# A change to a kernel

A Trainium2 kernel in raw Bass. Each change is traced through the code before it is run; then its result is given, and at the end why.

## The inputs

From the reference program:

~~~python
kernel_name = 'mk_seq_preln_d1_jaxref_r8_251525'
_drawn_inputs = setup_inputs
def setup_inputs(seed: int=0):
    np.random.seed(seed)
    _w = jnp.asarray
    def _L0_attn_setup():
        import jax, jax.numpy as jnp
        import numpy as np
        B, S, IN_DIM, D_MODEL, NUM_HEADS = (4, 256, 128, 128, 16)
        HEAD_DIM = D_MODEL // NUM_HEADS
        CAUSAL = True
        NEG = -9000000000000000.0
        def _xavier(key, shape):
            fan_out, fan_in = shape
            limit = (6.0 / (fan_in + fan_out)) ** 0.5
            return jax.random.uniform(key, shape, jnp.float32, -limit, limit)
        key = jax.random.key(seed)
        ks = jax.random.split(key, 5)
        x = jax.random.normal(ks[0], (B, S, IN_DIM), jnp.float32)
        Wq = _xavier(ks[1], (D_MODEL, IN_DIM))
        Wk = _xavier(ks[2], (D_MODEL, IN_DIM))
        Wv = _xavier(ks[3], (D_MODEL, IN_DIM))
        Wo = _xavier(ks[4], (D_MODEL, D_MODEL))
        bq = jnp.zeros((D_MODEL,), jnp.float32)
        bk = jnp.zeros((D_MODEL,), jnp.float32)
        bv = jnp.zeros((D_MODEL,), jnp.float32)
        bo = jnp.zeros((D_MODEL,), jnp.float32)
        return {'x': x, 'Wq': Wq, 'bq': bq, 'Wk': Wk, 'bk': bk, 'Wv': Wv, 'bv': bv, 'Wo': Wo, 'bo': bo}
    _L0_attn_in = _L0_attn_setup()
    def _L0_ffn_setup():
        import jax, jax.numpy as jnp
        import numpy as np
        B, S, H, I, E = (2, 512, 128, 64, 8)
        key = jax.random.key(seed)
        ks = jax.random.split(key, 5)
        scale_h = 1.0 / np.sqrt(H)
        scale_i = 1.0 / np.sqrt(I)
        return {'hidden_states': jax.random.normal(ks[0], (B, S, H), dtype=jnp.float32), 'gate_w': jax.random.normal(ks[1], (E, H), dtype=jnp.float32) * scale_h, 'w_gate': jax.random.normal(ks[2], (E, I, H), dtype=jnp.float32) * scale_h, 'w_up': jax.random.normal(ks[3], (E, I, H), dtype=jnp.float32) * scale_h, 'w_down': jax.random.normal(ks[4], (E, H, I), dtype=jnp.float32) * scale_i}
    _L0_ffn_in = _L0_ffn_setup()
    _d = {'L0_attn_x': _L0_attn_in['x'], 'L0_attn_Wq': _L0_attn_in['Wq'], 'L0_attn_bq': _L0_attn_in['bq'], 'L0_attn_Wk': _L0_attn_in['Wk'], 'L0_attn_bk': _L0_attn_in['bk'], 'L0_attn_Wv': _L0_attn_in['Wv'], 'L0_attn_bv': _L0_attn_in['bv'], 'L0_attn_Wo': _L0_attn_in['Wo'], 'L0_attn_bo': _L0_attn_in['bo'], 'L0_ffn_gate_w': _L0_ffn_in['gate_w'], 'L0_ffn_w_gate': _L0_ffn_in['w_gate'], 'L0_ffn_w_up': _L0_ffn_in['w_up'], 'L0_ffn_w_down': _L0_ffn_in['w_down']}
    _x0 = _d['L0_attn_x']
    _d['L0_attn_x'] = jax.random.normal(jax.random.fold_in(jax.random.key(seed), 1), (4, 1024, 128), dtype=_x0.dtype)
    del _x0
    return _d
def setup_inputs(seed=0):
    import zlib
    import numpy as np
    out = dict(_drawn_inputs(seed))
    spreads = {'L0_attn_bq': (0.0, 0.1),
     'L0_attn_bk': (0.0, 0.1),
     'L0_attn_bv': (0.0, 0.1),
     'L0_attn_bo': (0.0, 0.1)}
    factors = {}
    for name, (base, spread) in spreads.items():
        noise = np.random.default_rng([zlib.crc32(name.encode()), seed]).standard_normal(out[name].shape)
        drawn = base * np.exp(spread * noise) if base else spread * noise
        out[name] = jnp.asarray(drawn.astype(out[name].dtype))
    for name, factor in factors.items():
        out[name] = (out[name] * factor).astype(out[name].dtype)
    return out
~~~

## The kernel

This version passes the check below.

~~~python
import concourse.bass as bass
from concourse import mybir
from contextlib import ExitStack
FP32 = mybir.dt.float32
BF16 = mybir.dt.bfloat16
ALU = mybir.AluOpType
ACT = mybir.ActivationFunctionType
AX = mybir.AxisListType
P = 128
BATCH, SEQ, DIM = 4, 1024, 128
HEADS, HD = 16, 8
EXPERTS, INNER = 8, 64
PAIRS = EXPERTS // 2
HALF = 512
TPH = HALF // P
TILES = BATCH * SEQ // P
STEPS = BATCH * SEQ // HALF
GH = 4
UNITS = BATCH * HEADS // GH
UPB = UNITS // BATCH
PART_ROWS = ((0, 3), (3, 2), (5, 1))
ROWS = 6 * HD
ROWS_M = ROWS + 3
INV_COLS = HEADS * SEQ // P
EPS = 1e-5
SCALE = float(HD) ** -0.5
MASKED = -1e30
LOWEST = -3e38
SLOTS = [(c, j, max(0, P * j - HALF * c), HALF - max(0, P * j - HALF * c))
         for c in range(2) for j in range(TPH * (c + 1))]
DIAG = [i for i, (c, j, _, _) in enumerate(SLOTS) if j >= TPH * c]
LAST = {c: max(i for i, s in enumerate(SLOTS) if s[0] == c) for c in range(2)}
LOADS = [(i, rg, s, 1) for i, sl in enumerate(SLOTS) if sl[3] > HALF // 2 for s in range(2) for rg in range(2)]
LOADS += [(i, rg, 0, 2) for i, sl in enumerate(SLOTS) if sl[3] <= HALF // 2 for rg in range(2)]
LOADS.sort(key=lambda l: (l[0], l[2], l[1]))
NL = len(LOADS)
SLOT_LOADS = [[n for n, l in enumerate(LOADS) if l[0] == i] for i in range(len(SLOTS))]
PIECES = []
PIECES.append((P, 0, [(qt, s, P * qt, True) for qt in (0, 4) for s in range(2)]))
PIECES.append((2 * P, 0, [(1, s, 0, True) for s in range(2)]))
PIECES.append((P, 0, [(qt, s, P * qt, True) for qt in (2, 6) for s in range(2)]))
PIECES.append((2 * P, 1, [(2, s, 0, False) for s in range(2)]))
PIECES += [(HALF, 0, [(3, s, 0, True)]) for s in range(2)]
NC0 = len(PIECES)
PIECES.append((2 * P, 0, [(5, s, HALF, True) for s in range(2)]))
PIECES.append((2 * P, 1, [(6, s, HALF, False) for s in range(2)]))
PIECES += [(HALF, 0, [(7, s, HALF, True)]) for s in range(2)]
PIECES += [(HALF, 2, [(qt, s, 0, False)]) for qt in range(4, 8) for s in range(2)]
NP = len(PIECES)
ORDER = "PSPSSVSSPSVSSaVPSSSPVPSSSPSVSPSSVSPSSVPSSPVSSPVbSSSPVPSSPSVSPSSSSPSPSVSS"
LATE = 3
NB = 4
def unit_order(u):
    out = []
    seen = {"S": 0, "V": 0, "P": 0}
    for letter in ORDER:
        n = seen.get(letter, 0)
        seen[letter] = n + 1
        if letter == "S":
            out.append(("load", u, n))
        elif letter == "V":
            if n >= LATE:
                out.append(("values", u, n - LATE))
            elif u:
                out.append(("values", u - 1, len(SLOTS) - LATE + n))
        elif letter == "a":
            out.append(("turn", u, 1))
        elif u + 1 < UNITS:
            out.append(("piece", u + 1, n) if letter == "P" else ("turn", u + 1, 0))
    assert seen["S"] == NL and seen["V"] == len(SLOTS) and seen["P"] == NP
    if u == UNITS - 1:
        out += [("values", u, len(SLOTS) - LATE + n) for n in range(LATE)]
    return out
LEAD = [("piece", 0, n) for n in range(NP)]
LEAD.insert(NC0 + 3, ("turn", 0, 0))
ORDERS = [unit_order(u) for u in range(UNITS)]
USES = [e for e in LEAD + [e for o in ORDERS for e in o] if e[0] in ("piece", "turn")]
USE = {e: r for r, e in enumerate(USES)}
def slot_at(u, i):
    return u * len(SLOTS) + i
def load_at(u, n):
    return u * NL + n
def slot_loaded(u, i):
    return load_at(u, SLOT_LOADS[i][-1]) + 1
def diag_at(u, i):
    return u * len(DIAG) + DIAG.index(i) + 1
def layer_kernel(nc, x, wq_t, wk_t, wv_t, wo_t, bq, bk, bv, bo, gate_t, wg_t, wu_t, wd_t, out):
    split = nc.dram_tensor("split_parts", (2, 3, UNITS, HD, GH * SEQ), BF16, kind="Internal").ap()
    inverse = nc.dram_tensor("inverse_sums", (UNITS * GH, SEQ), FP32, kind="Internal").ap()
    sums = nc.dram_tensor("value_sums", (UNITS, GH, HD + 1, SEQ), FP32, kind="Internal").ap()
    x_tiles = x.rearrange("b (n p) f -> p (b n) f", p=P)
    out_tiles = out.rearrange("b (n p) f -> p (b n) f", p=P)
    ctx = ExitStack()
    with ctx:
        def sb(name, shape, dt=FP32):
            return ctx.enter_context(nc.sbuf_tensor(name, shape, dt))
        def sem(name):
            return ctx.enter_context(nc.semaphore(name))
        w_qkv = sb("w_qkv", [P, 3, DIM])
        w_o = sb("w_o", [P, DIM])
        w_gate = sb("w_gate", [P, EXPERTS])
        w_g = sb("w_g", [P, EXPERTS * INNER])
        w_u = sb("w_u", [P, EXPERTS * INNER])
        w_d = sb("w_d", [P, PAIRS, DIM])
        b_qk = sb("b_qk", [P, 2])
        b_v = sb("b_v", [P, 1])
        b_o = sb("b_o", [P, DIM])
        ident = sb("ident", [P, P])
        ident_b = sb("ident_b", [P, P], BF16)
        pick = sb("pick", [P, 2, P], BF16)
        shade = sb("shade", [P, 2, P], BF16)
        shut = sb("shut", [EXPERTS, EXPERTS * INNER], BF16)
        ramp = sb("ramp", [P, TPH, EXPERTS])
        minus_half = sb("minus_half", [P, TPH])
        x_sb = sb("x_sb", [P, TILES, DIM])
        v_all = sb("v_all", [P, BATCH, SEQ // P, UPB * GH, HD + 1])
        stats = sb("stats", [P, 2, TPH, 6])
        moments = sb("moments", [P, 2, TPH, 2])
        spread = sb("spread", [P, 2, TPH])
        rstd = sb("rstd", [P, 2, TPH])
        xn = sb("xn", [P, 2, TPH, DIM])
        xn_t = sb("xn_t", [P, 2, HALF])
        qk = sb("qk", [P, 2, 2, HALF])
        rest = sb("rest", [P, 2, 2, HALF])
        part = sb("part", [P, 2, 2, 3, HALF], BF16)
        q_rows = sb("q_rows", [P, 3, 2, SEQ], BF16)
        k_rows = sb("k_rows", [P, 3, 2, SEQ], BF16)
        prob = sb("prob", [P, NB, GH, HALF])
        top_p = sb("top_p", [P, 3, SEQ // P, GH])
        top = sb("top", [P, 2, TPH, GH])
        top_rest = sb("top_rest", [P, 2, TPH, GH])
        top_part = sb("top_part", [P, 2, TPH, 2, 3, 2], BF16)
        top_rows = sb("top_rows", [12, 2, HALF], BF16)
        sum_sb = sb("sum_sb", [P, 2, HALF])
        numer, denom = qk[:, 0, :, :], qk[:, 1, :, :]
        attn = rest[:, 0, :, :]
        inv = sb("inv", [P, BATCH, INV_COLS])
        best = sb("best", [P, 2, TPH])
        hit = sb("hit", [P, 2, TPH, EXPERTS])
        first = sb("first", [P, 2, TPH])
        refused = sb("refused", [P, 2, TPH, EXPERTS], BF16)
        refused_t = sb("refused_t", [EXPERTS, HALF], BF16)
        weight = sb("weight", [P, 2, TPH])
        xs = sb("xs", [P, 2, TPH, DIM])
        xs_t = sb("xs_t", [P, 2, HALF])
        hidden, silu = prob[:, 0, :, :], prob[:, 1, 0:2, :]
        y = sb("y", [P, 2, TPH, DIM])
        ps = ctx.enter_context(nc.psum_tensor("ps", [P, 8, HALF], FP32))
        BANK_V = 3
        BANK_PROJ, BANK_TURN, BANK_ROUTE, BANK_GATE, BANK_UP, BANK_DOWN = 5, 6, 7, (0, 1), (2, 4), 3
        def pair_banks(r):
            return slice(4 + 2 * (r % 2), 6 + 2 * (r % 2))
        def pair_of(name):
            return [sem(name + "_0"), sem(name + "_1")]
        weights_in = sem("weights_in")
        bias_in = sem("bias_in")
        bv_wide_set = sem("bv_wide_set")
        bias_mm = sem("bias_mm")
        bias_set = sem("bias_set")
        qkv_in = sem("qkv_in")
        x_in = [sem(f"x_in_{n}") for n in range(STEPS)]
        k_rows_set = sem("k_rows_set")
        const_set = sem("const_set")
        v_ones_set = sem("v_ones_set")
        top_low_set = sem("top_low_set")
        bank_v_set = sem("bank_v_set")
        moments_set = pair_of("moments_set")
        rstd_set = pair_of("rstd_set")
        xn_set = pair_of("xn_set")
        turned = pair_of("turned")
        xn_t_set = pair_of("xn_t_set")
        qk_mm = pair_of("qk_mm")
        v_mm = pair_of("v_mm")
        qk_set = pair_of("qk_set")
        part2_set = pair_of("part2_set")
        part3_set = pair_of("part3_set")
        v_set = pair_of("v_set")
        split_out = pair_of("split_out")
        dve_chain = sem("dve_chain")
        pool_chain = sem("pool_chain")
        rows_in = [sem(f"rows_in_{k}") for k in range(3)]
        top_in = [[sem(f"top_in_{k}_{c}") for c in range(2)] for k in range(3)]
        load_mm = sem("load_mm")
        exp_done = sem("exp_done")
        diag_done = sem("diag_done")
        values_mm = sem("values_mm")
        sum_set = sem("sum_set")
        sum_out = pair_of("sum_out")
        use_mm = sem("use_mm")
        use_free = sem("use_free")
        top_set = sem("top_set")
        top_part_set = sem("top_part_set")
        bo_added = sem("bo_added")
        attn_in = pair_of("attn_in")
        sums_in = sem("sums_in")
        inv_set = sem("inv_set")
        inv_out = sem("inv_out")
        attn_set = sem("attn_set")
        proj_mm = sem("proj_mm")
        moments3 = sem("moments3")
        rstd3 = sem("rstd3")
        xn3 = sem("xn3")
        xn_turned = sem("xn_turned")
        xn_t3 = sem("xn_t3")
        logit_mm = sem("logit_mm")
        best_set = sem("best_set")
        tanh_set = sem("tanh_set")
        refused_set = sem("refused_set")
        refused_turned = sem("refused_turned")
        refused_t_set = sem("refused_t_set")
        xs_set = sem("xs_set")
        xs_turned = sem("xs_turned")
        xs_t_set = sem("xs_t_set")
        gate_mm = sem("gate_mm")
        up_mm = sem("up_mm")
        silu_set = sem("silu_set")
        hidden_set = sem("hidden_set")
        down_mm = sem("down_mm")
        y_set = sem("y_set")
        y_out = pair_of("y_out")
        def hold(eng, s, value):
            if value > 0:
                eng.wait_ge(s, value)
        class Chain:
            def __init__(self, eng, s):
                self.eng, self.s, self.n = eng, s, 0
            def link(self, ins):
                self.n += 1
                ins.then_inc(self.s, 1)
                self.eng.wait_ge(self.s, self.n)
        FRONT = (4, 7, 8)
        block = ctx.enter_context(nc.Block())
        @block.sync
        def _(sp):
            def load_x(n):
                sp.dma_start(x_sb[:, n * TPH:(n + 1) * TPH, :],
                             x_tiles[:, n * TPH:(n + 1) * TPH, :]).then_inc(x_in[n], 16)
            load_x(0)
            for dst, src in ((w_qkv[:, 0, :], wq_t), (w_qkv[:, 1, :], wk_t), (w_qkv[:, 2, :], wv_t),
                             (b_qk[:, 0:1], bq), (b_qk[:, 1:2], bk)):
                sp.dma_start(dst, src).then_inc(qkv_in, 16)
            for dst, src in ((b_v[:], bv), (w_o[:], wo_t), (b_o[:], bo.to_broadcast((P, DIM)))):
                sp.dma_start(dst, src).then_inc(bias_in, 16)
            for n in range(1, STEPS):
                load_x(n)
            def send_parts(b, h):
                sp.wait_ge(part3_set[h], b + 1)
                sp.dma_start(split[:, :, b * UPB:(b + 1) * UPB, :, :]
                             .rearrange("s n u d (g t) -> (u d g) (s n) t", g=GH)
                             [:, :, h * HALF:(h + 1) * HALF],
                             part[:, h, :, :, :].rearrange("p s n t -> p (s n) t")
                             ).then_inc(split_out[h], 16)
            def load_rows(u):
                k = u % 3
                for rg in range(2):
                    heads = slice(2 * rg * SEQ, (2 * rg + 2) * SEQ)
                    for first_row, n in PART_ROWS:
                        q_part = {3: 0, 2: 1, 1: 2}[n]
                        rows = slice(64 * rg + first_row * HD, 64 * rg + (first_row + n) * HD)
                        sp.dma_start(q_rows[rows, k, :, :].rearrange("p s t -> p (s t)"),
                                     split[0, q_part:q_part + 1, u, :, heads].to_broadcast((n, HD, 2 * SEQ))
                                     ).then_inc(rows_in[k], 16)
                        sp.dma_start(k_rows[rows, k, :, :].rearrange("p s t -> p (s t)"),
                                     split[1, 0:n, u, :, heads]).then_inc(rows_in[k], 16)
            def send_top(u, c):
                k = u % 3
                sp.wait_ge(use_free, USE["turn", u, c] + 1)
                for rg in range(2):
                    sp.dma_start(q_rows[64 * rg + ROWS:64 * rg + ROWS_M, k, :, c * HALF:(c + 1) * HALF],
                                 top_rows[6 * rg:6 * rg + 6, c, :]).then_inc(top_in[k][c], 16)
            def send_sums(u, c):
                sp.wait_ge(sum_set, 2 * u + c + 1)
                for g in range(GH):
                    sp.dma_start(sums[u, g, :, c * HALF:(c + 1) * HALF],
                                 sum_sb[32 * g:32 * g + HD + 1, c, :]).then_inc(sum_out[c], 16)
            for b in range(BATCH - 1):
                for h in range(2):
                    send_parts(b, h)
            for h in range(2):
                sp.wait_ge(split_out[h], 16)
            sp.wait_ge(k_rows_set, 1)
            load_rows(0)
            for h in range(2):
                send_parts(BATCH - 1, h)
            load_rows(1)
            for dst, src in ((w_gate[:], gate_t), (w_g[:], wg_t), (w_u[:], wu_t),
                             (w_d[:], wd_t.rearrange("(q r) f -> r q f", q=PAIRS))):
                sp.dma_start(dst, src).then_inc(weights_in, 16)
            for h in range(2):
                sp.wait_ge(split_out[h], 16 * BATCH)
            send_top(0, 0)
            def step(u, between=None):
                send_top(u, 1)
                if between:
                    between()
                if u + 2 < UNITS:
                    hold(sp, load_mm, load_at(u, 0))
                    load_rows(u + 2)
                send_sums(u, 0)
                if u + 1 < UNITS:
                    send_top(u + 1, 0)
                send_sums(u, 1)
            def load_sums(b):
                sp.dma_start(inv[:, b, :], sums[b * UPB:(b + 1) * UPB, :, HD, :]
                             .rearrange("u g (c t) -> (u g) c t", t=INV_COLS)).then_inc(sums_in, 16)
            def store_inverse(b):
                sp.dma_start(inverse[b * HEADS:(b + 1) * HEADS, :]
                             .rearrange("h (c t) -> h c t", t=INV_COLS), inv[:, b, :]).then_inc(inv_out, 16)
            def load_attn(b, h):
                tokens = slice(h * HALF, (h + 1) * HALF)
                sp.dma_start(numer[:, h, :], sums[b * UPB:(b + 1) * UPB, :, 0:HD, tokens]
                             .rearrange("u g d t -> (u g) d t")).then_inc(attn_in[h], 16)
                sp.dma_start(denom[:, h, :], inverse[b * HEADS:(b + 1) * HEADS, None, tokens]
                             .to_broadcast((HEADS, HD, HALF))).then_inc(attn_in[h], 16)
            def first_attn():
                sp.wait_ge(inv_out, 16)
                load_attn(0, 0)
                load_attn(0, 1)
                for b in range(1, BATCH - 1):
                    store_inverse(b)
            for u in range(UNITS - 1):
                step(u)
                if u == UNITS - 3:
                    for c in range(2):
                        sp.wait_ge(sum_out[c], 64 * UPB * (BATCH - 1))
                    for b in range(BATCH - 1):
                        load_sums(b)
            sp.wait_ge(inv_set, 1)
            store_inverse(0)
            step(UNITS - 1, first_attn)
            for c in range(2):
                sp.wait_ge(sum_out[c], 64 * UNITS)
            load_sums(BATCH - 1)
            def store(b, h):
                sp.wait_ge(y_set, b * 2 + h + 1)
                sp.dma_start(out_tiles[:, b * (2 * TPH) + h * TPH:b * (2 * TPH) + (h + 1) * TPH, :],
                             y[:, h, :, :]).then_inc(y_out[h], 16)
            def reload(b):
                for h in range(2):
                    sp.wait_ge(attn_set, b * 2 + h + 1)
                    load_attn(b + 1, h)
                    store(b, h)
            sp.wait_ge(inv_out, 16 * (BATCH - 1))
            reload(0)
            sp.wait_ge(inv_set, 2)
            store_inverse(BATCH - 1)
            sp.wait_ge(inv_out, 16 * BATCH)
            for b in range(1, BATCH - 1):
                reload(b)
            for h in range(2):
                store(BATCH - 1, h)
            for h in range(2):
                sp.wait_ge(y_out[h], 16 * BATCH)
        @block.gpsimd
        def _(pool):
            chain = Chain(pool, pool_chain)
            g = nc.gpsimd
            chain.link(g.memset(ident[:], 0.0))
            chain.link(g.affine_select(out=ident[:], in_=ident[:], pattern=[[-1, P]], base=0,
                                       channel_multiplier=1, compare_op=ALU.not_equal, fill=1.0))
            g.tensor_copy(ident_b[:], ident[:]).then_inc(const_set, 1)
            g.memset(minus_half[:], -0.5).then_inc(const_set, 1)
            for e in range(EXPERTS):
                last = g.memset(ramp[:, :, e:e + 1], float(EXPERTS - e))
            last.then_inc(const_set, 1)
            chain.link(g.memset(shut[:], MASKED))
            chain.link(g.affine_select(out=shut[:], in_=shut[:], pattern=[[1, EXPERTS * INNER]], base=0,
                                       channel_multiplier=-INNER, compare_op=ALU.is_ge, fill=0.0))
            g.affine_select(out=shut[:], in_=shut[:], pattern=[[-1, EXPERTS * INNER]], base=INNER - 1,
                            channel_multiplier=INNER, compare_op=ALU.is_ge, fill=0.0).then_inc(const_set, 1)
            def rsqrt(h, dst_sem):
                chain.link(g.tensor_scalar(spread[:, h, :], moments[:, h, :, 1], EPS, None, ALU.add))
                g.tensor_tensor(rstd[:, h, :], spread[:, h, :], minus_half[:], ALU.pow).then_inc(dst_sem, 1)
            pool.wait_ge(const_set, 4)
            def rsqrt1(b, h):
                pool.wait_ge(moments_set[h], b + 1)
                rsqrt(h, rstd_set[h])
            def third(b, h):
                pool.wait_ge(part2_set[h], b + 1)
                g.tensor_tensor(part[:, h, :, 2, :], rest[:, h, :, :], part[:, h, :, 1, :],
                                ALU.subtract).then_inc(part3_set[h], 1)
            rsqrt1(0, 0)
            rsqrt1(0, 1)
            rsqrt1(1, 0)
            g.memset(k_rows[:], -1.0).then_inc(k_rows_set, 1)
            chain.link(g.memset(pick[:], 0.0))
            chain.link(g.memset(shade[:], 0.0))
            for rg in range(2):
                rows = slice(64 * rg, 64 * rg + 64)
                for e in range(2):
                    chain.link(g.affine_select(out=pick[rows, e, :], in_=pick[rows, e, :], pattern=[[-1, P]],
                                               base=64 * e, channel_multiplier=1, compare_op=ALU.not_equal,
                                               fill=1.0))
                    chain.link(g.affine_select(out=shade[rows, e, :], in_=shade[rows, e, :], pattern=[[-1, P]],
                                               base=64 * e, channel_multiplier=1, compare_op=ALU.is_ge,
                                               fill=MASKED))
            g.memset(v_all[:, :, :, :, HD:HD + 1], 1.0).then_inc(v_ones_set, 1)
            for b in range(BATCH - 1):
                rsqrt1(b + 1, 1)
                third(b, 0)
                if b + 2 < BATCH:
                    rsqrt1(b + 2, 0)
                third(b, 1)
            third(BATCH - 1, 0)
            third(BATCH - 1, 1)
            def split_top(u, c):
                pool.wait_ge(top_set, 2 * u + c + 1)
                if u:
                    pool.wait_ge(use_mm, USE["turn", u - 1, c] + 1)
                src = top[:, c].rearrange("p i (r s) -> p i r s", r=2)
                rest_of = top_rest[:, c].rearrange("p i (r s) -> p i r s", r=2)
                parts = top_part[:, c]
                chain.link(g.tensor_copy(parts[:, :, :, 0, :], src))
                chain.link(g.tensor_tensor(rest_of, src, parts[:, :, :, 0, :], ALU.subtract))
                chain.link(g.tensor_copy(parts[:, :, :, 1, :], rest_of))
                g.tensor_tensor(parts[:, :, :, 2, :], rest_of, parts[:, :, :, 1, :],
                                ALU.subtract).then_inc(top_part_set, 1)
            split_top(0, 0)
            def add_bo(i):
                for j in range(TPH):
                    last = g.tensor_tensor(x_sb[:, i * TPH + j, :], x_sb[:, i * TPH + j, :], b_o[:], ALU.add)
                last.then_inc(bo_added, 1)
            pool.wait_ge(bias_set, 1)
            for i in range(STEPS):
                add_bo(i)
            split_top(0, 1)
            def step(u, between=None):
                for i in range(len(SLOTS)):
                    if between:
                        between(i)
                    if i in DIAG:
                        pool.wait_ge(exp_done, slot_loaded(u, i))
                        blockv = prob[:, i % NB, :, 0:P]
                        g.affine_select(out=blockv, in_=blockv, pattern=[[0, GH], [1, P]], base=0,
                                        channel_multiplier=-1, compare_op=ALU.is_ge,
                                        fill=0.0).then_inc(diag_done, 1)
                    if i == 3 and u + 1 < UNITS:
                        split_top(u + 1, 0)
                if u + 1 < UNITS:
                    split_top(u + 1, 1)
            def weigh(b, h):
                pool.wait_ge(attn_in[h], b * 32 + 32)
                g.tensor_tensor(attn[:, h, :], numer[:, h, :], denom[:, h, :], ALU.mult).then_inc(attn_set, 1)
            def rsqrt3(n, h):
                pool.wait_ge(moments3, n)
                rsqrt(h, rstd3)
            def lead_in(i):
                if i == FRONT[0]:
                    weigh(0, 0)
                    weigh(0, 1)
                    rsqrt3(1, 0)
            for u in range(UNITS - 1):
                step(u)
            step(UNITS - 1, lead_in)
            rsqrt3(2, 1)
            for b in range(BATCH - 1):
                for h in range(2):
                    weigh(b + 1, h)
                    rsqrt3(b * 2 + h + 3, h)
        @block.scalar
        def _(act):
            a = nc.scalar
            act.wait_ge(qkv_in, 16 * 5)
            def copy_xn(b, h):
                act.wait_ge(turned[h], b + 1)
                hold(act, v_mm[h], b)
                a.activation(xn_t[:, h, :], ps[:, 4 * h, :], ACT.Copy).then_inc(xn_t_set[h], 1)
            def copy_qkv(b, h):
                act.wait_ge(qk_mm[h], b + 1)
                hold(act, part2_set[h], b)
                for side in range(2):
                    a.activation(qk[:, h, side, :], ps[:, 4 * h + 1 + side, :], ACT.Identity,
                                 bias=b_qk[:, side:side + 1])
                hold(act, split_out[h], b * 16)
                for side in range(2):
                    last = a.activation(part[:, h, side, 0, :], ps[:, 4 * h + 1 + side, :], ACT.Identity,
                                        bias=b_qk[:, side:side + 1])
                last.then_inc(qk_set[h], 1)
                act.wait_ge(v_mm[h], b + 1)
                a.activation(v_all[:, b, h * TPH:(h + 1) * TPH, :, 0:HD],
                             ps[:, 4 * h + 3, :].rearrange("p (j g d) -> p j g d", j=TPH, d=HD),
                             ACT.Copy).then_inc(v_set[h], 1)
            copy_xn(0, 0)
            for b in range(BATCH - 1):
                copy_xn(b, 1)
                copy_qkv(b, 0)
                copy_xn(b + 1, 0)
                copy_qkv(b, 1)
            copy_xn(BATCH - 1, 1)
            copy_qkv(BATCH - 1, 0)
            copy_qkv(BATCH - 1, 1)
            def take_sums(u, c):
                act.wait_ge(values_mm, slot_at(u, LAST[c]) + 1)
                hold(act, sum_out[c], 64 * u)
                a.activation(sum_sb[:, c, :], ps[:, BANK_V, :], ACT.Copy).then_inc(sum_set, 1)
            def step(u, between=None):
                for n, (i, rg, s, heads) in enumerate(LOADS):
                    cols = SLOTS[i][3]
                    act.wait_ge(load_mm, load_at(u, n) + 1)
                    if n == SLOT_LOADS[i][0]:
                        hold(act, values_mm, slot_at(u, i) - NB + 1)
                    g0 = 2 * rg + s
                    a.activation(prob[:, i % NB, g0:g0 + heads, 0:cols],
                                 ps[:, load_at(u, n) % 3, 0:heads * cols].rearrange("p (s t) -> p s t", s=heads),
                                 ACT.Exp, scale=SCALE).then_inc(exp_done, 1)
                    if n == SLOT_LOADS[i][-1]:
                        if i == 1 and u:
                            take_sums(u - 1, 1)
                        if i == LAST[0] + 2:
                            take_sums(u, 0)
                        if between:
                            between(i)
            for u in range(UNITS - 1):
                step(u)
            def copy_xn3(n, h):
                act.wait_ge(xn_turned, n)
                a.activation(xn_t[:, h, :], ps[:, BANK_TURN, :], ACT.Copy).then_inc(xn_t3, 1)
            def tanh(n, h):
                act.wait_ge(best_set, n)
                a.activation(weight[:, h, :], best[:, h, :], ACT.Tanh, scale=0.5).then_inc(tanh_set, 1)
            def copy_refused(n):
                act.wait_ge(refused_turned, n)
                a.activation(refused_t[:], ps[0:EXPERTS, BANK_ROUTE, :].bitcast(BF16)[:, HALF:],
                             ACT.Copy).then_inc(refused_t_set, 1)
            def copy_xs(n, h):
                act.wait_ge(xs_turned, n)
                a.activation(xs_t[:, h, :], ps[:, BANK_TURN, :], ACT.Copy).then_inc(xs_t_set, 1)
            def lead_in(i):
                if i == FRONT[1] + 1:
                    copy_xn3(1, 0)
                if i == FRONT[2] + 1:
                    tanh(1, 0)
            step(UNITS - 1, lead_in)
            take_sums(UNITS - 1, 1)
            def back(n4, pr):
                act.wait_ge(gate_mm, n4 + pr + 1)
                hold(act, hidden_set, n4 + pr - 1)
                a.activation(silu[:, pr % 2, :], ps[:, BANK_GATE[pr % 2], :], ACT.Silu).then_inc(silu_set, 1)
            copy_refused(1)
            copy_xs(1, 0)
            for n in range(1, STEPS + 1):
                n4, h = 4 * (n - 1), (n - 1) % 2
                more = n < STEPS
                back(n4, 0)
                if more:
                    copy_xn3(n + 1, 1 - h)
                back(n4, 1)
                if more:
                    tanh(n + 1, 1 - h)
                back(n4, 2)
                back(n4, 3)
                if more:
                    copy_refused(n + 1)
                    copy_xs(n + 1, 1 - h)
        @block.vector
        def _(dve):
            chain = Chain(dve, dve_chain)
            v = nc.vector
            def count_moments(src, h, done):
                for i in range(TPH):
                    last = v.bn_stats(stats[:, h, i, :], src(i))
                chain.link(last)
                for i in range(TPH):
                    last = v.bn_aggr(moments[:, h, i, :], stats[:, h, i, :])
                last.then_inc(done, 1)
            def normalise(src, h, done):
                for i in range(TPH):
                    last = v.tensor_scalar(xn[:, h, i, :], src(i), moments[:, h, i, 0:1], rstd[:, h, i:i + 1],
                                           ALU.subtract, ALU.mult)
                last.then_inc(done, 1)
            def x_of(b, h):
                return lambda i: x_sb[:, b * (2 * TPH) + h * TPH + i, :]
            def measure(b, h):
                dve.wait_ge(x_in[2 * b + h], 16)
                count_moments(x_of(b, h), h, moments_set[h])
            def scale(b, h):
                hold(dve, turned[h], b)
                dve.wait_ge(rstd_set[h], b + 1)
                normalise(x_of(b, h), h, xn_set[h])
            def take_parts(b, h):
                hold(dve, split_out[h], b * 16)
                hold(dve, part3_set[h], b)
                dve.wait_ge(qk_set[h], b + 1)
                chain.link(v.tensor_tensor(rest[:, h, :, :], qk[:, h, :, :], part[:, h, :, 0, :],
                                           ALU.subtract))
                v.tensor_copy(part[:, h, :, 1, :], rest[:, h, :, :]).then_inc(part2_set[h], 1)
            v.memset(top_p[:], LOWEST).then_inc(top_low_set, 1)
            measure(0, 0)
            measure(0, 1)
            scale(0, 0)
            dve.wait_ge(bias_in, 16 * 3)
            v.tensor_copy(xs[:, 0, 0, :], b_v[:].to_broadcast((P, DIM))).then_inc(bv_wide_set, 1)
            measure(1, 0)
            dve.wait_ge(bias_mm, 1)
            v.tensor_tensor(b_o[:], b_o[:], ps[:, 7, 0:DIM], ALU.add).then_inc(bias_set, 1)
            scale(0, 1)
            for b in range(BATCH - 1):
                measure(b + 1, 1)
                scale(b + 1, 0)
                take_parts(b, 0)
                if b + 2 < BATCH:
                    measure(b + 2, 0)
                scale(b + 1, 1)
                take_parts(b, 1)
            take_parts(BATCH - 1, 0)
            take_parts(BATCH - 1, 1)
            dve.wait_ge(v_set[0], BATCH)
            v.memset(ps[:, BANK_V, :], 0.0).then_inc(bank_v_set, 1)
            dve.wait_ge(top_low_set, 1)
            def piece(n, r):
                width, place, blocks = PIECES[n]
                banks = ps[:, pair_banks(r), :]
                if width == P:
                    qts = slice(blocks[0][0], blocks[2][0] + 1, blocks[2][0] - blocks[0][0])
                    return v.tensor_reduce(
                        top_p[:, place, qts, :].rearrange("p x (r s) -> p r x s", r=2),
                        banks.rearrange("p r (x s t) -> p r x s t", x=2, s=2), AX.X, ALU.max)
                qt, s = blocks[0][0], blocks[0][1]
                if width == 2 * P:
                    return v.tensor_reduce(top_p[:, place, qt, :],
                                           banks.rearrange("p r (s t) -> p (r s) t", s=2), AX.X, ALU.max)
                return v.tensor_reduce(top_p[:, place, qt, s:s + 3:2], banks, AX.X, ALU.max)
            def turn(c, r):
                src = ps[0:12, pair_banks(r).start, :].bitcast(BF16)[:, 0:HALF]
                return v.tensor_copy(top_rows[:, c, :], src)
            def join(u, c):
                if u:
                    dve.wait_ge(top_part_set, 2 * (u - 1) + c + 1)
                v.tensor_reduce(top[:, c].rearrange("p i g -> p (i g)"),
                                top_p[:, 0:2 + c, c * TPH:(c + 1) * TPH, :].rearrange("p r i g -> p (i g) r"),
                                AX.X, ALU.max).then_inc(top_set, 1)
            def take(e):
                kind, u, n = e
                r = USE[e]
                if kind == "turn" and u:
                    dve.wait_ge(top_in[(u - 1) % 3][n], 32 * ((u - 1) // 3 + 1))
                if kind == "piece" and n in (0, NC0) and u:
                    dve.wait_ge(top_set, 2 * (u - 1) + 2)
                dve.wait_ge(use_mm, r + 1)
                ins = piece(n, r) if kind == "piece" else turn(n, r)
                ins.then_inc(use_free, 1)
                if kind == "piece" and n in (NC0 - 1, NP - 1):
                    dve.wait_ge(use_free, r + 1)
                    join(u, 0 if n == NC0 - 1 else 1)
            def invert(b0, b1):
                v.reciprocal(inv[:, b0:b1], inv[:, b0:b1]).then_inc(inv_set, 1)
            for e in LEAD:
                take(e)
            for u in range(UNITS):
                if u == UNITS - 1:
                    dve.wait_ge(sums_in, 16 * (BATCH - 1))
                    invert(0, BATCH - 1)
                for e in ORDERS[u]:
                    if e[0] in ("piece", "turn"):
                        take(e)
            def x1_of(b, h):
                return x_sb[:, b * (2 * TPH) + h * TPH:b * (2 * TPH) + (h + 1) * TPH, :]
            def residual(n, b, h):
                dve.wait_ge(bo_added, n)
                dve.wait_ge(proj_mm, n)
                chain.link(v.tensor_tensor(x1_of(b, h), ps[:, BANK_PROJ, :].rearrange("p (n f) -> p n f", n=TPH),
                                           x1_of(b, h), ALU.add))
                count_moments(x_of(b, h), h, moments3)
                dve.wait_ge(rstd3, n)
                normalise(x_of(b, h), h, xn3)
            def route(n, h):
                dve.wait_ge(logit_mm, n)
                logits = ps[:, BANK_ROUTE, 0:TPH * EXPERTS].rearrange("p (n e) -> p n e", n=TPH)
                v.tensor_reduce(best[:, h, :], logits, AX.X, ALU.max).then_inc(best_set, 1)
                dve.wait_ge(best_set, n)
                chain.link(v.tensor_tensor(hit[:, h], logits,
                                           best[:, h, :, None].to_broadcast((P, TPH, EXPERTS)), ALU.is_equal))
                chain.link(v.tensor_tensor(hit[:, h], hit[:, h], ramp[:], ALU.mult))
                chain.link(v.tensor_reduce(first[:, h, :], hit[:, h], AX.X, ALU.max))
                v.tensor_tensor(refused[:, h], hit[:, h],
                                first[:, h, :, None].to_broadcast((P, TPH, EXPERTS)),
                                ALU.not_equal).then_inc(refused_set, 1)
                dve.wait_ge(tanh_set, n)
                chain.link(v.tensor_scalar(weight[:, h, :], weight[:, h, :], 0.5, 0.5, ALU.mult, ALU.add))
                for i in range(TPH):
                    last = v.tensor_scalar(xs[:, h, i, :], xn[:, h, i, :], weight[:, h, i:i + 1], None, ALU.mult)
                last.then_inc(xs_set, 1)
            def back(n4, pr):
                dve.wait_ge(up_mm, n4 + pr + 1)
                dve.wait_ge(silu_set, n4 + pr + 1)
                v.tensor_tensor(hidden[:, pr, :], ps[:, BANK_UP[pr % 2], :], silu[:, pr % 2, :],
                                ALU.mult).then_inc(hidden_set, 1)
            def finish(n, b, h):
                dve.wait_ge(down_mm, n)
                hold(dve, y_out[h], b * 16)
                v.tensor_tensor(y[:, h, :, :], ps[:, BANK_DOWN, :].rearrange("p (n f) -> p n f", n=TPH),
                                x1_of(b, h), ALU.add).then_inc(y_set, 1)
            residual(1, 0, 0)
            route(1, 0)
            residual(2, 0, 1)
            for n in range(1, STEPS + 1):
                b, h = divmod(n - 1, 2)
                n4 = 4 * (n - 1)
                if n == 3:
                    dve.wait_ge(sums_in, 16 * BATCH)
                    invert(BATCH - 1, BATCH)
                back(n4, 0)
                back(n4, 1)
                if n < STEPS:
                    route(n + 1, 1 - h)
                back(n4, 2)
                back(n4, 3)
                if n + 2 <= STEPS:
                    residual(n + 2, b + 1, h)
                finish(n, b, h)
        @block.tensor
        def _(pe):
            mm = nc.tensor.matmul
            pe.wait_ge(const_set, 4)
            pe.wait_ge(qkv_in, 16 * 5)
            def turn_tiles(src, bank):
                for i in range(TPH):
                    last = nc.tensor.transpose(ps[:, bank, i * P:(i + 1) * P], src[:, i, :], ident[:])
                return last
            def turn1(b, h):
                pe.wait_ge(xn_set[h], b + 1)
                hold(pe, xn_t_set[h], b)
                turn_tiles(xn[:, h], 4 * h).then_inc(turned[h], 1)
            def project_qk(b, h):
                pe.wait_ge(xn_t_set[h], b + 1)
                hold(pe, qk_set[h], b)
                for side in range(2):
                    last = mm(ps[:, 4 * h + 1 + side, :], w_qkv[:, side, :], xn_t[:, h, :], start=True, stop=True)
                last.then_inc(qk_mm[h], 1)
            def project_v(b, h):
                hold(pe, v_set[h], b)
                for i in range(TPH):
                    last = mm(ps[:, 4 * h + 3, i * P:(i + 1) * P], xn_t[:, h, i * P:(i + 1) * P],
                              w_qkv[:, 2, :], start=True, stop=True)
                last.then_inc(v_mm[h], 1)
            turn1(0, 0)
            pe.wait_ge(bv_wide_set, 1)
            mm(ps[:, 7, 0:DIM], xs[:, 0, 0, :], w_o[:], start=True, stop=True).then_inc(bias_mm, 1)
            pe.wait_ge(bias_set, 1)
            for b in range(BATCH):
                project_qk(b, 0)
                turn1(b, 1)
                project_v(b, 0)
                project_qk(b, 1)
                if b + 1 < BATCH:
                    turn1(b + 1, 0)
                project_v(b, 1)
            for h in range(2):
                pe.wait_ge(qk_set[h], BATCH)
                pe.wait_ge(v_set[h], BATCH)
            def piece(u, n, r):
                width, _, blocks = PIECES[n]
                k = u % 3
                first_bank = pair_banks(r).start
                masked = [blk[3] for blk in blocks]
                for m, (qt, s, k0, _) in enumerate(blocks):
                    for rg in range(2):
                        rows = slice(64 * rg, 64 * rg + ROWS)
                        last = mm(ps[:, first_bank + rg, m * width:(m + 1) * width],
                                  q_rows[rows, k, s, qt * P:(qt + 1) * P],
                                  k_rows[rows, k, s, k0:k0 + width],
                                  start=(m == 0), stop=not masked[0], skip_group_check=True)
                if masked[0]:
                    for e in range(2):
                        for rg in range(2):
                            rows = slice(64 * rg, 64 * rg + 64)
                            dst = (ps[:, first_bank + rg, :].rearrange("p (m t) -> p m t", t=width)
                                   [:, :, width - P + 64 * e:width])
                            last = mm(dst, pick[rows, e, :],
                                      shade[rows, e, None, 64 * e:P].to_broadcast((64, len(blocks), P - 64 * e)),
                                      start=False, stop=True, skip_group_check=True)
                return last
            def turn(c, r):
                bank_b = ps[0:12, pair_banks(r).start, :].bitcast(BF16)
                for i in range(TPH):
                    last = nc.tensor.transpose(bank_b[:, i * P:(i + 1) * P],
                                               top_part[:, c, i].rearrange("p r n s -> p (r n s)"), ident_b[:])
                return last
            def use(e):
                kind, u, n = e
                r = USE[e]
                if kind == "turn":
                    pe.wait_ge(top_part_set, 2 * u + n + 1)
                elif n == 0:
                    pe.wait_ge(rows_in[u % 3], 192 * (u // 3 + 1))
                hold(pe, use_free, r - 1)
                ins = piece(u, n, r) if kind == "piece" else turn(n, r)
                ins.then_inc(use_mm, 1)
            def load(u, n):
                i, rg, s, heads = LOADS[n]
                c, j, q0, cols = SLOTS[i]
                k = u % 3
                l = load_at(u, n)
                if n == SLOT_LOADS[i][0] and j == 0:
                    pe.wait_ge(top_in[k][c], 32 * (u // 3 + 1))
                hold(pe, exp_done, l - 2)
                rows = slice(64 * rg, 64 * rg + ROWS_M)
                for m in range(heads):
                    last = mm(ps[:, l % 3, m * cols:(m + 1) * cols],
                              k_rows[rows, k, s + m, j * P:(j + 1) * P],
                              q_rows[rows, k, s + m, c * HALF + q0:(c + 1) * HALF],
                              start=True, stop=True)
                last.then_inc(load_mm, 1)
            def values(u, i):
                c, j, q0, n = SLOTS[i]
                b, first_head = u // UPB, (u % UPB) * GH
                if j == 0:
                    hold(pe, sum_set, 2 * u + c)
                if i in DIAG:
                    pe.wait_ge(diag_done, diag_at(u, i))
                else:
                    pe.wait_ge(exp_done, slot_loaded(u, i))
                for g in range(GH):
                    last = mm(ps[32 * g:32 * g + HD + 1, BANK_V, q0:HALF], v_all[:, b, j, first_head + g, :],
                              prob[:, i % NB, g, 0:n], start=(j == 0), stop=(i == LAST[c]))
                last.then_inc(values_mm, 1)
            pe.wait_ge(v_ones_set, 1)
            pe.wait_ge(bank_v_set, 1)
            for e in LEAD:
                use(e)
            def project3(n, h):
                pe.wait_ge(attn_set, n)
                for i in range(TPH):
                    last = mm(ps[:, BANK_PROJ, i * P:(i + 1) * P], attn[:, h, i * P:(i + 1) * P], w_o[:],
                              start=True, stop=True)
                last.then_inc(proj_mm, 1)
            def turn_xn(n, h):
                pe.wait_ge(xn3, n)
                turn_tiles(xn[:, h], BANK_TURN).then_inc(xn_turned, 1)
            def logits(n, h):
                pe.wait_ge(xn_t3, n)
                for i in range(TPH):
                    last = mm(ps[:, BANK_ROUTE, i * EXPERTS:(i + 1) * EXPERTS], xn_t[:, h, i * P:(i + 1) * P],
                              w_gate[:], start=True, stop=True)
                last.then_inc(logit_mm, 1)
            def turn_refused(n, h):
                pe.wait_ge(refused_set, n)
                turned_rows = ps[0:EXPERTS, BANK_ROUTE, :].bitcast(BF16)[:, HALF:]
                for i in range(TPH):
                    last = nc.tensor.transpose(turned_rows[:, i * P:(i + 1) * P], refused[:, h, i, :], ident_b[:])
                last.then_inc(refused_turned, 1)
            def turn_xs(n, h):
                pe.wait_ge(xs_set, n)
                turn_tiles(xs[:, h], BANK_TURN).then_inc(xs_turned, 1)
            def back(n, n4, h, pr):
                if pr == 0:
                    pe.wait_ge(xs_t_set, n)
                    pe.wait_ge(refused_t_set, n)
                cols = slice(pr * P, (pr + 1) * P)
                hold(pe, silu_set, n4 + pr - 1)
                gate = ps[:, BANK_GATE[pr % 2], :]
                mm(gate, w_g[:, cols], xs_t[:, h, :], start=True, stop=False)
                mm(gate, shut[:, cols], refused_t[:], start=False, stop=True).then_inc(gate_mm, 1)
                hold(pe, hidden_set, n4 + pr - 1)
                mm(ps[:, BANK_UP[pr % 2], :], w_u[:, cols], xs_t[:, h, :], start=True, stop=True
                   ).then_inc(up_mm, 1)
            def down(n, n4):
                pe.wait_ge(hidden_set, n4 + PAIRS)
                hold(pe, y_set, n - 1)
                for i in range(TPH):
                    for pr in range(PAIRS):
                        last = mm(ps[:, BANK_DOWN, i * P:(i + 1) * P], hidden[:, pr, i * P:(i + 1) * P],
                                  w_d[:, pr, :], start=(pr == 0), stop=(pr == PAIRS - 1))
                last.then_inc(down_mm, 1)
            def lead_in(i):
                if i == FRONT[0]:
                    pe.wait_ge(use_free, len(USES))
                    pe.wait_ge(weights_in, 16 * 4)
                    project3(1, 0)
                if i == FRONT[1]:
                    turn_xn(1, 0)
                if i == FRONT[2]:
                    logits(1, 0)
                    project3(2, 1)
            for u in range(UNITS):
                for e in ORDERS[u]:
                    if e[0] == "load":
                        load(u, e[2])
                    elif e[0] == "values":
                        values(e[1], e[2])
                        if e[1] == UNITS - 1:
                            lead_in(e[2])
                    else:
                        use(e)
            turn_refused(1, 0)
            turn_xs(1, 0)
            pe.wait_ge(exp_done, load_at(UNITS, 0))
            pe.wait_ge(sum_set, 2 * UNITS)
            for n in range(1, STEPS + 1):
                n4, h = 4 * (n - 1), (n - 1) % 2
                more = n < STEPS
                back(n, n4, h, 0)
                if more:
                    turn_xn(n + 1, 1 - h)
                back(n, n4, h, 1)
                if more:
                    logits(n + 1, 1 - h)
                back(n, n4, h, 2)
                back(n, n4, h, 3)
                if n + 2 <= STEPS:
                    project3(n + 2, h)
                if more:
                    turn_refused(n + 1, 1 - h)
                    turn_xs(n + 1, 1 - h)
                down(n, n4)
def kernel(L0_attn_x, L0_attn_Wq, L0_attn_bq, L0_attn_Wk, L0_attn_bk, L0_attn_Wv, L0_attn_bv, L0_attn_Wo,
           L0_attn_bo, L0_ffn_gate_w, L0_ffn_w_gate, L0_ffn_w_up, L0_ffn_w_down):
    import numpy as np
    import concourse.bacc as bacc
    from concourse.bass_utils import run_bass_kernel_spmd
    def t(w):
        return np.ascontiguousarray(np.asarray(w).T)
    def by_unit(w):
        return np.ascontiguousarray(w.reshape(-1, HEADS // GH, GH, HD).transpose(0, 1, 3, 2)).reshape(-1, DIM)
    rows = EXPERTS * INNER
    given = {
        "x": np.asarray(L0_attn_x),
        "wq_t": by_unit(t(L0_attn_Wq)), "wk_t": by_unit(t(L0_attn_Wk)), "wv_t": t(L0_attn_Wv), "wo_t": t(L0_attn_Wo),
        "bq": by_unit(np.asarray(L0_attn_bq)).reshape(DIM, 1), "bk": by_unit(np.asarray(L0_attn_bk)).reshape(DIM, 1),
        "bv": np.asarray(L0_attn_bv).reshape(DIM, 1), "bo": np.asarray(L0_attn_bo).reshape(1, DIM),
        "gate_t": t(L0_ffn_gate_w),
        "wg_t": t(np.asarray(L0_ffn_w_gate).reshape(rows, DIM)),
        "wu_t": t(np.asarray(L0_ffn_w_up).reshape(rows, DIM)),
        "wd_t": np.ascontiguousarray(np.asarray(L0_ffn_w_down).transpose(0, 2, 1)).reshape(rows, DIM),
    }
    nc = bacc.Bacc("TRN2", target_bir_lowering=False, num_devices=1)
    args = [nc.dram_tensor(n, a.shape, FP32, kind="ExternalInput").ap() for n, a in given.items()]
    out = nc.dram_tensor("out", (BATCH, SEQ, DIM), FP32, kind="ExternalOutput").ap()
    layer_kernel(nc, *args, out)
    r = run_bass_kernel_spmd(nc, [given], core_ids=[0])
    return r.results[0]["out"]
~~~

## The check

Each version is built for the chip and then run in the instruction-level simulator with its race detector on. The run must end, and the outputs must be finite and agree with the reference within bounds. A version can fail by a data race, a semaphore race, a deadlock, NaN or inf, wrong values, a read of memory that it has not written, or a refusal by the build. The simulator fills memory that was never written with NaN and refuses most reads of bytes that still belong to an earlier tile.

## Change 1, to the kernel above

~~~diff
--- before.py
+++ after.py
@@ -47,9 +47,9 @@
 PIECES += [(HALF, 0, [(7, s, HALF, True)]) for s in range(2)]
 PIECES += [(HALF, 2, [(qt, s, 0, False)]) for qt in range(4, 8) for s in range(2)]
 NP = len(PIECES)
-ORDER = "PSPSSVSSPSVSSaVPSSSPVPSSSPSVSPSSVSPSSVPSSPVSSPVbSSSPVPSSPSVSPSSSSPSPSVSS"
+ORDER = "PSSSPSPSSVPSSVVaSSSPPVVSSSPSSPSSPSSSPSSPSVVPSSSPVVPSSPSVSPSSSbSPSPSSVVSS"
 LATE = 3
-NB = 4
+NB = 5
 def unit_order(u):
     out = []
     seen = {"S": 0, "V": 0, "P": 0}
@@ -434,7 +434,7 @@
                         g.affine_select(out=blockv, in_=blockv, pattern=[[0, GH], [1, P]], base=0,
                                         channel_multiplier=-1, compare_op=ALU.is_ge,
                                         fill=0.0).then_inc(diag_done, 1)
-                    if i == 3 and u + 1 < UNITS:
+                    if i == 4 and u + 1 < UNITS:
                         split_top(u + 1, 0)
                 if u + 1 < UNITS:
                     split_top(u + 1, 1)
@@ -506,7 +506,7 @@
                     if n == SLOT_LOADS[i][-1]:
                         if i == 1 and u:
                             take_sums(u - 1, 1)
-                        if i == LAST[0] + 2:
+                        if i == LAST[0] + 3:
                             take_sums(u, 0)
                         if between:
                             between(i)
~~~

### Trace

1. The hunks.
   - `ORDER` is rewritten: it permutes loads, values, pieces and turns on PE and DVE.
   - `NB` goes from 4 to 5: `prob` shape, `i % NB`, and the `values_mm` hold.
   - `split_top(u + 1, 0)` on gpsimd moves from `i == 3` to `i == 4`: `top_part`, `top_part_set`.
   - `take_sums(u, 0)` on scalar moves from slot 5 to slot 6: bank 3, `sum_set`.

2. Do the letters still count right? There are 12 slots. Slots 0, 1 and 4 to 9 have four loads; slots 2, 3, 10 and 11 have two, so `NL` is 40; `NP` is 18. The string holds 40 S, 12 V, 18 P, plus a and b. The assert holds.

3. Does `prob` fit? It grows from 32768 to 40960 bytes per partition. With x_sb 16384, v_all 18432, part, q_rows and k_rows at 12288 each, qk and rest at 8192 each, and the smaller tensors, the total is 172060 bytes. The Trainium skill's SBUF page gives about 208 KiB usable, so there is room.

4. Can PE deadlock with ACT? Load l holds `exp_done` at l - 2, so the exp of a slot's first load must have its values before the load three places on. Numbering S and V from 1: slot 2 (S9) needs old slot 9, V1, before S12. Slot 3 needs V2 before S14; slot 4 needs V3 before S16. Slot 5 needs V4 before S20, slot 6 V5 before S24, slot 7 V6 before S28, slot 8 V7 before S32. Slots 9 to 11 need V8 to V10 before S36, S40 and the end. The string meets every one.

5. Does the moved `take_sums` block? ACT reaches it after exp S24 and waits for slot 3's values, V7, which stands after S24. PE then issues S25 to S27, needing exps only through S24, and V8 (slot 4, `j == 0`) waits for `sum_set` at 2u + 1. That is met. At slot 1, `take_sums(u - 1, 1)` needs V3, before S9; V4 waits on its result. No cycle.

6. Does the gpsimd move block? Diagonal 3 is now before the split, so V7 is not held by it. The split needs the join after P6, which follows S11, and the next diagonal is 8. Turn a precedes S13, whose top rows it supplies; turn b waits for the earlier split. This closes too.

7. Which buffer does each slot use? `prob[:, i % NB, ...]` uses i within the unit, while the release is `hold(act, values_mm, slot_at(u, i) - NB + 1)`, a global count. With NB 4, twelve slots wrap evenly. With NB 5, slots 0 to 11 use buffers 0,1,2,3,4,0,1,2,3,4,0,1, and the next unit starts again at 0. Inside a unit the distance is five and the hold matches. Across the boundary, slot 0 follows slot 10 at distance two and slot 1 follows slot 11.

8. Does another wait cover the boundary? For u = 1, slot 0, `slot_at` is 12 and the hold is 8: values through slot 7 of unit 0. The last user of buffer 0 is slot 10, needing a count of 11. Its values are V2 of unit 1, after S8. S8's hold forces exps S1 to S5 to finish before V2, so all four heads of buffer 0 have been replaced by unit 1's slot 0. Slot 10's product is therefore wrong on every schedule.

9. Are any of these accesses unordered? For slot 10 gpsimd waits only for `exp_done` at `slot_loaded(0, 10)`, then rewrites `prob[:, 0, :, 0:P]`. ACT's first exp of unit 1 writes the same bytes after waiting for `load_mm` and `values_mm` at 8. Neither wait includes `diag_done` for slot 10; only its values, count 11, would carry it. The two writes are unordered. Buffer 1 likewise: V3 reads slot 11 while ACT writes exps S6 to S8 of slot 1, and S8 has ordered only through S5.

10. Do the tail aliases add trouble? `silu` is written after ACT's final `take_sums`, and `hidden` after PE waits for `sum_set` 32. Both follow the last values.

11. The fault is the local index modulo 5 against a global release count. It gives stale-buffer values and, earlier, the unordered gpsimd and ACT writes at the first unit boundary. The race detector should meet that pair before outputs are compared, so a data race is forecast, with wrong values behind it.

Verdict before the run: it fails with a data race (chance of passing: 2 in 100).

### Result

The version failed with a data race.

~~~text
RaceCondition: Single-core race (core 0)
WRITE(prob) without proper synchronization with prior op WRITE(prob) which is Pool instruction #107, but this WRITE is only synchronized with Pool instructions through #105.
Prior Instruction I-792 :  PL TensorScalarAffineSelect wait:S[exp_done]>=38 out=[dt.float32@prob_set:[[10240, 128], [512, 4], [1, 128]]] in=[R[Pool_zero], dt.float32@prob_set:[[10240, 128], [512, 4], [1, 128]]] base=0 pattern=[[0, 4], [1, 128]] channel_multiplier=-1 compare_op=AluOpType.is_ge fill_value=nan  update:S[diag_done]++1
Current Instruction I-1528 : ACT Activation wait:S[values_mm]>=8 out=[dt.float32@prob_set:[[10240, 128], [1, 512]]] in=[dt.float32@ps_set+512:[[4096, 128], [1, 512]], 0, 0.3535533905932738, 0] func=ActivationFunctionType.Exp  update:S[exp_done]++1
~~~

## Trying a fix

Steps 7 and 9: Pool #107 (I-792, `exp_done>=38`) is slot 10's mask; I-1528 (`values_mm>=8`) is unit 1's slot 0; both write buffer 0. All three `i % NB` uses need the global slot. Step 5 missed `lead_in`: `copy_xn3` after S32 needs V11 behind S36, which holds S33.

~~~diff
--- before.py
+++ after.py
@@ -431,5 +431,5 @@
                     if i in DIAG:
                         pool.wait_ge(exp_done, slot_loaded(u, i))
-                        blockv = prob[:, i % NB, :, 0:P]
+                        blockv = prob[:, slot_at(u, i) % NB, :, 0:P]
                         g.affine_select(out=blockv, in_=blockv, pattern=[[0, GH], [1, P]], base=0,
                                         channel_multiplier=-1, compare_op=ALU.is_ge,
@@ -501,5 +501,5 @@
                         hold(act, values_mm, slot_at(u, i) - NB + 1)
                     g0 = 2 * rg + s
-                    a.activation(prob[:, i % NB, g0:g0 + heads, 0:cols],
+                    a.activation(prob[:, slot_at(u, i) % NB, g0:g0 + heads, 0:cols],
                                  ps[:, load_at(u, n) % 3, 0:heads * cols].rearrange("p (s t) -> p s t", s=heads),
                                  ACT.Exp, scale=SCALE).then_inc(exp_done, 1)
@@ -527,5 +527,5 @@
                 a.activation(xs_t[:, h, :], ps[:, BANK_TURN, :], ACT.Copy).then_inc(xs_t_set, 1)
             def lead_in(i):
-                if i == FRONT[1] + 1:
+                if i == FRONT[1] + 2:
                     copy_xn3(1, 0)
                 if i == FRONT[2] + 1:
@@ -813,5 +813,5 @@
                 for g in range(GH):
                     last = mm(ps[32 * g:32 * g + HD + 1, BANK_V, q0:HALF], v_all[:, b, j, first_head + g, :],
-                              prob[:, i % NB, g, 0:n], start=(j == 0), stop=(i == LAST[c]))
+                              prob[:, slot_at(u, i) % NB, g, 0:n], start=(j == 0), stop=(i == LAST[c]))
                 last.then_inc(values_mm, 1)
             pe.wait_ge(v_ones_set, 1)
~~~

Every reuse of a buffer is now five global slots apart, exactly what the `values_mm` hold covers, and values wait for the mask. In the last unit ACT now reaches `copy_xn3` after S36; S38 needs only S35, so V11 and `turn_xn` can issue, then `logits` before `tanh` is needed. Space is unchanged. The remaining risk is another ordering cycle in the last unit; the recount finds none. Chance of passing: 90 in 100.

The patched version passed the check.

The run confirms that the four lines together pass; it was not made on a chip. The global index cures the reported race and keeps the depth of five, the new order and both moves. The `copy_xn3` line was not run alone, so the deadlock rests on the code. With that line the copy follows slot 9's exps, in the same trip as `tanh(1, 0)`. The printed code shows no other local buffer index to mend.

## Why change 1 failed

The rule comes from the code: a release counted `NB` slots back protects a buffer only if each reuse is at least `NB` slots on. With `NB = 4` the twelve slots of a unit are three whole rounds, so the local index equalled the global one modulo four and the hold was enough.

The second rule is that an in-order engine must not wait for work which another engine can reach only after the first one's later instructions; the old order kept V11 ahead of S33.

A chip would meet this fault too (not run). By the code, V2 of unit 1 follows S8, whose `exp_done` hold covers exps S1 to S5, so slot 10's probabilities are replaced before they are multiplied.

The trace in hindsight. Steps 7 to 9 decided it. Recounting confirms 40 loads, 172060 bytes and the S and V placements.

Step 6 states the order rightly, but the word "now" in "Diagonal 3 is now before the split" wrongly credits it to the move: in the passing kernel `affine_select` already stood ahead of `split_top` within the `i == 3` trip, and slot 4 is not in `DIAG`, so that move leaves the Pool order unchanged.

Steps 4 and 5 close for the loads, values and `take_sums`, which the patched version keeps as changed. They answer the deadlock question too early, because they leave out the `lead_in` calls of the last unit. The failing run stopped at the race and never reached that unit, so no run showed the deadlock.

The buffer 1 conflict of step 9 is absent from the patched version too, since its index is global.

To carry over. When a ring's depth changes, check that it divides the number of slots per unit if the index is local but the release count is global. Test the first reuse across the unit boundary, not only reuse inside a unit. When an order string changes, also recheck the calls hooked to its places, in the last unit above all.
